# A change to a kernel

A Trainium2 kernel in raw Bass. Each change is traced through the code before it is run; then its result is given, and at the end why.

## The kernel

This version passes the check below. Parts that the changes do not touch are left out, as marked.

~~~python
import concourse.bass as bass
from concourse import mybir
from contextlib import ExitStack
F32 = mybir.dt.float32
BF16 = mybir.dt.bfloat16
F32R = mybir.dt.float32r
ALU = mybir.AluOpType
ACT = mybir.ActivationFunctionType
AX = mybir.AxisListType
P = 128
B, S, D = 2, 4096, 256
H, HD = 16, 16
E, FI = 8, 256
TOK = B * S
KC = D // P
GT = 512
NG = TOK // GT
GPB = S // GT
TPG = GT // P
NT = TOK // P
HEADS = B * H
KB = S // P
QH = S // 2
QSUB = QH // GT
QT = QH // P
BANKS = S // GT
RINGB = 4
MAXIMA = 3 * BANKS // RINGB
AHEAD = 4
SUPERS = 2 * B * H
TERMS = 3 * HD
ROWSM = TERMS + 2
VC = 32
PRING = 16
STB = 3
SLOTS = KB * QSUB
DIVIDE_AT = 14
RING = 2
HELD = 4
ORDER = ((0, 1, 0), (0, 0, 1))
FIRST = 4
SCALE = HD ** -0.5
EPS = 1e-5
CENTER, LOWER, UPPER = 0.36787944117144233, 0.5 - 0.28768207245178085, 0.5
TINY = 1e-8
DMA = 16
def tools(nc, ctx):
    def sb(name, shape, dt):
        return ctx.enter_context(nc.sbuf_tensor(name, shape, dt))
    def pb(name, shape, dt):
        return ctx.enter_context(nc.psum_tensor(name, shape, dt))
    def sem(name):
        return ctx.enter_context(nc.semaphore(name))
# ... lines 54 to 61 left out
        last = nc.tensor.matmul(out, lhs[k][a], rhs[k][b], start=(n == 0), stop=(n == len(terms) - 1))
# ... lines 63 to 71 left out
        w, half = ((0, 0), (1, 0), (1, 1), (0, 1))[part_n]
        for grp in range(2):
            for term in range(3):
                head_rows(nc, c, w, 0, 0, grp, term, half * QH, QH).then_inc(c.first_in[part_n], DMA)
def setup_phase(nc, a, c):
    with ExitStack() as ctx:
        sb, pb, sem = tools(nc, ctx)
        wnat = sb("wnat", [P, 4, KC, D], F32)
        raw = [sb(f"raw{n}", [P, E, KC, FI], F32) for n in range(3)]
        wr = sb("wr", [P, KC, E], F32)
        bq, temp = sb("bq", [P, KC], F32), sb("temp", [P, 1], F32)
        psT = [pb(f"psT{i}", [P, 512], F32) for i in range(2)]
        s_w = sem("w_loaded")
        s_raw = [sem(f"experts_loaded{n}") for n in range(3)]
        s_zero = sem("zeroed")
        s_id = sem("identity_ready")
        s_const = sem("constants_ready")
        s_t = sem("weight_transposed")
        s_high = sem("high_ready")
        s_low = sem("low_ready")
        s_ehigh = sem("expert_high_ready")
        s_small = sem("small_loaded")
        ones = sb("ones", [P, 2 * S // P], F32)
        s_ones = sem("ones_set")
        s_stored = sem("ones_stored")
        block = ctx.enter_context(nc.Block())
        @block.sync
        def _(sp):
            for n, name in enumerate(("Wq", "Wk", "Wv", "Wo")):
                sp.dma_start(wnat[:, n, :, :], a[name].rearrange("(c p) i -> p c i", p=P)).then_inc(s_w, DMA)
            sp.dma_start(bq[:, :], a["bq"].rearrange("(c p) -> p c", p=P), allow_slow_non_contiguous=True).then_inc(s_small, DMA)
            sp.dma_start(c.bk[:, :], a["bk"].rearrange("(c p) -> p c", p=P), allow_slow_non_contiguous=True).then_inc(s_small, DMA)
            sp.dma_start(c.bv[:, :], a["bv"].partition_broadcast(P)).then_inc(s_small, DMA)
            sp.dma_start(c.bo[:, :], a["bo"].partition_broadcast(P)).then_inc(s_small, DMA)
            sp.dma_start(temp[:, :], a["temperature"].partition_broadcast(P)).then_inc(s_small, DMA)
            sp.dma_start(wr[:, :, :], a["Wr"].rearrange("(c p) e -> p c e", p=P)).then_inc(s_small, DMA)
            for n, name in enumerate(("Wg", "Wu", "Wd")):
                sp.dma_start(raw[n][:, :, :, :], a[name].rearrange("e (c p) i -> p e c i", p=P)).then_inc(s_raw[n], DMA)
            sp.wait_ge(s_ones, 1)
            sp.dma_start(c.ones_d.rearrange("r (x f) -> (r x) f", x=P // 2), ones[:, :]).then_inc(s_stored, DMA)
            sp.wait_ge(s_stored, DMA)
        @block.gpsimd
        def _(pool):
            nc.gpsimd.memset(c.ident[:, :], 0.0).then_inc(s_zero, 1)
            nc.gpsimd.memset(c.before[:, :, :], 1.0).then_inc(s_zero, 1)
            nc.gpsimd.memset(ones[:, :], 1.0).then_inc(s_ones, 1)
            pool.wait_ge(s_zero, 2)
            nc.gpsimd.affine_select(out=c.ident[:, :], in_=c.ident[:, :], compare_op=ALU.not_equal, fill=1.0,
                                    base=0, pattern=[[-1, P]], channel_multiplier=1).then_inc(s_id, 1)
            nc.gpsimd.affine_select(out=c.before[:, :, :], in_=c.before[:, :, :], compare_op=ALU.is_gt, fill=0.0,
                                    base=0, pattern=[[1, E], [-1, E]], channel_multiplier=0).then_inc(s_id, 1)
            pool.wait_ge(s_ehigh, 3 * 2)
            nc.gpsimd.tensor_tensor(c.experts[1][:, 2, E - 2:, :, :], raw[2][:, E - 2:, :, :], c.experts[0][:, 2, E - 2:, :, :], ALU.subtract).then_inc(s_id, 1)
        @block.tensor
        def _(pe):
            pe.wait_ge(s_id, 1)
            pe.wait_ge(s_w, 4 * DMA)
            for n in range(4):
                for i in range(KC):
                    u = KC * n + i
                    if u >= 2:
                        pe.wait_ge(s_low, u - 1)
                    for o in range(KC):
                        last = nc.tensor.transpose(psT[u % 2][:, o * P:(o + 1) * P], wnat[:, n, o, i * P:(i + 1) * P], c.ident[:, :])
                    last.then_inc(s_t, 1)
        @block.scalar
        def _(act):
            for u in range(4 * KC):
                act.wait_ge(s_t, u + 1)
                nc.scalar.activation(c.wT[u // KC][0][:, u % KC, :], psT[u % 2][:, 0:D], ACT.Identity,
                                     scale=SCALE if u < KC else 1.0).then_inc(s_high, 1)
            for n in range(3):
                act.wait_ge(s_raw[n], DMA)
                for e0 in (0, E // 2):
                    nc.scalar.activation(c.experts[0][:, n, e0:e0 + E // 2, :, :], raw[n][:, e0:e0 + E // 2, :, :], ACT.Identity).then_inc(s_ehigh, 1)
        @block.vector
        def _(dve):
            for n in range(4):
                for i in range(KC):
                    u = KC * n + i
                    dve.wait_ge(s_high, u + 1)
                    nc.vector.scalar_tensor_tensor(out=c.wT[n][1][:, i, :], in0=psT[u % 2][:, 0:D], scalar=SCALE if n == 0 else 1.0,
                                                   in1=c.wT[n][0][:, i, :].bitcast(F32), op0=ALU.mult, op1=ALU.subtract).then_inc(s_low, 1)
            dve.wait_ge(s_id, 1)
            nc.vector.memset(c.eps[:, :], EPS).then_inc(s_const, 1)
            dve.wait_ge(s_small, 6 * DMA)
            nc.vector.tensor_scalar(c.bqs[:, :], bq[:, :], SCALE, None, ALU.mult).then_inc(s_const, 1)
            nc.vector.reciprocal(c.rtemp[:, :], temp[:, :]).then_inc(s_const, 1)
            nc.vector.tensor_copy(c.wr[0][:, :, :], wr[:, :, :]).then_inc(s_const, 1)
            dve.wait_ge(s_const, 4)
            nc.vector.tensor_tensor(c.wr[1][:, :, :], wr[:, :, :], c.wr[0][:, :, :], ALU.subtract).then_inc(s_const, 1)
            for n in range(3):
                for half, e0 in enumerate((0, E // 2)):
                    e1 = E - 2 if n == 2 and e0 else e0 + E // 2
                    dve.wait_ge(s_ehigh, 2 * n + half + 1)
                    nc.vector.tensor_tensor(c.experts[1][:, n, e0:e1, :, :], raw[n][:, e0:e1, :, :], c.experts[0][:, n, e0:e1, :, :],
                                            ALU.subtract).then_inc(s_const, 1)
MISC = (("x", 0), ("x", 1), ("route", 0), ("q", 0), ("q", 1), ("k", 0), ("k", 1), ("v", 0), ("v", 1))
MISC_AFTER = {1: (0, 1), 2: (2,), 3: (3, 4), 5: (5, 6), 7: (7, 8)}
SPLITS = 2 * KC
LINKS = 25
def token_phase(nc, a, c):
    with ExitStack() as ctx:
        sb, pb, sem = tools(nc, ctx)
        x_in = [sb(f"x_in{i}", [P, TPG, D], F32) for i in range(2)]
        base = [sb(f"base{i}", [P, TPG, D], F32) for i in range(2)]
# ... lines 178 to 180 left out
        gated = [sb(f"gated{i}", [P, GT], F32) for i in range(2)]
        hraw = [sb(f"hraw{i}", [P, GT], F32) for i in range(2)]
        hid = [[sb(f"hid{i}{hl}", [P, KC, GT], F32R) for hl in range(2)] for i in range(2)]
        v_sb = [sb(f"v_sb{i}", [P, 2, D], F32) for i in range(2)]
        stats = sb("stats", [P, TPG, 6], F32)
        mv = sb("mv", [P, TPG, 2], F32)
        std = sb("std", [P, TPG], F32)
        rstd = sb("rstd", [P, TPG], F32)
# ... lines 189 to 195 left out
        down = [pb(f"down{i}", [P, 2, D], F32) for i in range(2)]
# ... lines 197 to 215 left out
        base_init = sem("base_init")
        base_stored = [sem(f"base_stored{i}") for i in range(2)]
        last_base_stored = sem("last_base_stored")
        vchain = sem("vector_chain")
        passed = sem("passed")
        block = ctx.enter_context(nc.Block())
        def rolled(engine, before, body):
            before()
            with engine.Fori(0, NG // 2 - 1) as gg:
                body(2 * gg, 0, False, True)
                body(2 * gg + 1, 1, False, True)
            body(NG - 2, 0, False, False)
            body(NG - 1, 1, True, False)
# ... lines 229 to 231 left out
        def _(sp):
            def load(g, par):
                sp.dma_start(x_in[par][:, :, :], tokens_of(a["x"], g)).then_inc(x_loaded[par], DMA)
            def store_parts(g):
                for u in range(SPLITS):
                    w, half = divmod(u, KC)
                    wait_alone(sp, misc_free, g * len(MISC) + KC + 1 + u + 1, passed)
                    sp.dma_start(c.parts_d[w, :, bass.ds((g // GPB) * D + half * P, P), bass.ds((g % GPB) * GT, GT)].rearrange("r p t -> p r t"),
                                 part[u % 2][:, :, :].bitcast(F32)).then_inc(parts_stored[u % 2], DMA)
            def store_v(g):
                for i in range(2):
                    wait_alone(sp, misc_free, g * len(MISC) + len(MISC) - 1 + i, passed)
                    sp.dma_start(c.v_d[bass.ds(g * GT + 2 * i * P, 2 * P), :].rearrange("(t p) d -> p t d", p=P),
                                 v_sb[i][:, :, :]).then_inc(v_stored[i], DMA)
            def before():
                for i in range(2):
                    sp.sem_inc(base_stored[i], DMA)
                    sp.sem_inc(parts_stored[i], DMA)
                    sp.sem_inc(v_stored[i], DMA)
                load(0, 0)
                load(1, 1)
                store_parts(0)
                store_v(0)
            def body(g, par, last, more):
                if more:
                    sp.wait_ge(xn_done, g + 1)
                    wait_alone(sp, base_init, g + 1, passed)
                    load(g + 2, par)
                if not last:
                    store_parts(g + 1)
                    store_v(g + 1)
                if last:
                    for i in range(2):
                        sp.wait_ge(parts_stored[i], (SPLITS // 2 * NG + 1) * DMA)
                    sp.wait_ge(gu_full, NG * E * KC)
                    first_head(nc, c, (0, 1))
                else:
                    wait_alone(sp, down_used, (g + 1) * E * 2 + 2, passed)
                    sp.dma_start(tokens_of(c.base_d, g), base[par][:, :, :]).then_inc(base_stored[par], DMA)
            rolled(sp, before, body)
            sp.wait_ge(last_base_stored, DMA)
            for i in range(2):
                sp.wait_ge(base_stored[i], (NG // 2 + 1 - i) * DMA)
                sp.wait_ge(parts_stored[i], (SPLITS // 2 * NG + 1) * DMA)
                sp.wait_ge(v_stored[i], (NG + 1) * DMA)
        def pieces(pair, c0=0, cols=None):
            return [[v[:, k, c0:c0 + cols if cols else None] for v in pair] for k in range(KC)]
        def tile_of(pair, t):
            return pieces(pair, t * P, P)
        @block.tensor
        def _(pe):
            def misc_unit(g, par, n, first):
                kind, i = MISC[n]
                if n >= 2 or not first:
                    pe.wait_ge(misc_free, g * len(MISC) + n - 1)
                bank = misc[(par * len(MISC) + n) % 2]
                if kind == "x":
                    pe.wait_ge(xn_done, g + 1)
                    for t in range(TPG):
                        last = nc.tensor.transpose(bank[:, t * P:(t + 1) * P], xn[:, t, i * P:(i + 1) * P], c.ident[:, :])
                elif kind == "route":
                    pe.wait_ge(misc_free, g * len(MISC) + KC)
                    for t in range(TPG):
                        last = product(nc, bank[:, t * E:(t + 1) * E], tile_of(xT[par], t), pieces(c.wr), low_low=True)
                elif kind in "qk":
                    last = product(nc, bank[:, :], pieces(c.wT["qk".index(kind)], i * P, P), pieces(xT[par]))
                else:
                    for j in range(2):
                        last = product(nc, bank[:, j * D:(j + 1) * D], tile_of(xT[par], 2 * i + j), pieces(c.wT[2]))
                last.then_inc(misc_full, 1)
            def expert(w, e, c0, cols):
                return [[v[:, w, e, k, c0:c0 + cols] for v in c.experts] for k in range(KC)]
            def gate_up(g, par, e):
                for half in range(KC):
                    pe.wait_ge(hid_ready, (g * E + e) * KC + half + 1)
                    for w, bank in ((0, gate[half]), (1, up[half])):
                        last = product(nc, bank[:, :], expert(w, e, half * P, P), pieces(xT[par]))
                    last.then_inc(gu_full, 1)
            def down_proj(g, e):
                idx = g * E + e
                pe.wait_ge(hl_ready, idx * KC + KC + 2)
                for hf in range(2):
                    pe.wait_ge(down_used, idx * 2 + hf + 1)
                    for j in range(2):
                        t = 2 * hf + j
                        last = product(nc, down[hf][:, j, :], tile_of(hid[e % 2], t), expert(2, e, 0, D))
                    last.then_inc(down_full, 1)
            def before():
                for n in range(len(MISC)):
                    misc_unit(0, 0, n, True)
            def body(g, par, last, more):
                for e in range(E):
                    gate_up(g, par, e)
                    if e:
                        down_proj(g, e - 1)
                    if not last:
                        for n in MISC_AFTER.get(e, ()):
                            misc_unit(g + 1, 1 - par, n, False)
                down_proj(g, E - 1)
            rolled(pe, before, body)
        @block.scalar
        def _(act):
            def root(g):
                act.wait_ge(stats_done, g + 1)
                nc.scalar.activation(std[:, :], mv[:, :, 1], ACT.Sqrt, bias=c.eps[:, 0:1]).then_inc(std_done, 1)
            def misc_unit(g, par, n):
                kind, i = MISC[n]
                if kind == "route":
                    act.wait_ge(misc_free, g * len(MISC) + n + 1)
                    nc.scalar.activation(rt[:, 1, :, :], rt[:, 0, :, :], ACT.Exp, scale=-1.0).then_inc(exp_given, 1)
                    act.wait_ge(dist_ready, g + 1)
                    nc.scalar.activation(rt[:, 6, :, :], rt[:, 5, :, :], ACT.Exp, scale=-1.0 / 0.1).then_inc(exp_given, 1)
                    nc.scalar.activation(rt[:, 7, :, :], rt[:, 5, :, :], ACT.Exp, scale=-1.0 / 0.3).then_inc(exp_given, 1)
                    return
                if kind == "v":
                    return
                act.wait_ge(misc_full, g * len(MISC) + n + 1)
                bank = misc[(par * len(MISC) + n) % 2]
                if kind == "x":
                    nc.scalar.activation(xT[par][0][:, i, :], bank[:, :], ACT.Identity).then_inc(xh_ready, 1)
                    return
                u = (0 if kind == "q" else KC) + i
                bias = c.bqs if kind == "q" else c.bk
                act.wait_ge(parts_stored[u % 2], (g * (SPLITS // 2) + u // 2 + 1) * DMA)
                nc.scalar.activation(part[u % 2][:, 0, :], bank[:, :], ACT.Identity, bias=bias[:, i:i + 1]).then_inc(high_given, 1)
            def before():
                root(0)
                for n in range(len(MISC)):
                    misc_unit(0, 0, n)
            def body(g, par, last, more):
                for e in range(E):
                    for half in range(KC):
                        act.wait_ge(gu_full, (g * E + e) * KC + half + 1)
                        nc.scalar.activation(gated[half][:, :], gate[half][:, :], ACT.Silu).then_inc(silu_done, 1)
                    for half in range(KC):
                        act.wait_ge(hid_ready, (g * E + e) * KC + half + 1 + 2)
                        nc.scalar.activation(hid[e % 2][0][:, half, :], hraw[half][:, :], ACT.Identity).then_inc(hh_ready, 1)
                    if not last:
                        if e == 0:
                            root(g + 1)
                        for n in MISC_AFTER.get(e, ()):
                            misc_unit(g + 1, 1 - par, n)
            rolled(act, before, body)
        @block.gpsimd
        def _(pool):
            def base_start(g, par):
                pool.wait_ge(x_loaded[par], (g // 2 + 1) * DMA)
                pool.wait_ge(base_stored[par], (g // 2 + 1) * DMA)
                for t in range(TPG):
                    ins = nc.gpsimd.tensor_tensor(base[par][:, t, :], x_in[par][:, t, :], c.bo[:, :], ALU.add)
                ins.then_inc(base_init, 1)
            def before():
                pool.sem_inc(hl_ready, 2)
                base_start(0, 0)
            def body(g, par, last, more):
                for e in range(E):
                    for half in range(KC):
                        pool.wait_ge(hh_ready, (g * E + e) * KC + half + 1)
                        nc.gpsimd.tensor_tensor(hid[e % 2][1][:, half, :], hraw[half][:, :], hid[e % 2][0][:, half, :],
                                                ALU.subtract).then_inc(hl_ready, 1)
                    if e == 0 and not last:
                        base_start(g + 1, 1 - par)
            rolled(pool, before, body)
            pool.wait_ge(down_used, NG * E * 2 + 2)
            pool.dma_start(tokens_of(c.base_d, NG - 1), base[1][:, :, :]).then_inc(last_base_stored, DMA)
        @block.vector
        def _(dve):
            def step(instruction, s, value):
                instruction.then_inc(s, 1)
                dve.wait_ge(s, value)
            def norm(g, par, first):
                dve.wait_ge(x_loaded[par], (g // 2 + 1) * DMA)
                for t in range(TPG):
                    ins = nc.vector.bn_stats(stats[:, t, :], x_in[par][:, t, :])
                ins.then_inc(vchain, 1)
                wait_alone(dve, vchain, g * LINKS + 1, passed)
                for t in range(TPG):
                    ins = nc.vector.bn_aggr(mv[:, t, :], stats[:, t, :])
                ins.then_inc(stats_done, 1)
                dve.wait_ge(std_done, g + 1)
                step(nc.vector.reciprocal(rstd[:, :], std[:, :]), vchain, g * LINKS + 2)
                if not first:
                    dve.wait_ge(misc_free, (g - 1) * len(MISC) + KC)
                for t in range(TPG):
                    ins = nc.vector.tensor_scalar(xn[:, t, :], x_in[par][:, t, :], mv[:, t, 0:1], rstd[:, t:t + 1],
                                                  ALU.subtract, ALU.mult)
                ins.then_inc(xn_done, 1)
            def route(g, par, n):
# ... lines 420 to 425 left out
                def over(v):
                    return v.unsqueeze(2).broadcast_to([P, TPG, E])
                dve.wait_ge(misc_full, g * len(MISC) + n + 1)
                bank = misc[(par * len(MISC) + n) % 2]
                nc.vector.tensor_scalar(z, bank[:, 0:TPG * E].rearrange("p (t e) -> p t e", e=E), c.rtemp[:, 0:1], None,
                                        ALU.mult).then_inc(misc_free, 1)
                dve.wait_ge(exp_given, g * 3 + 1)
                link(nc.vector.tensor_scalar(den, ez, 1.0, None, ALU.add))
                link(nc.vector.reciprocal(inh, den))
                link(nc.vector.tensor_scalar(off, inh, CENTER, None, ALU.subtract))
                nc.vector.scalar_tensor_tensor(out=dist, in0=off, scalar=-1.0, in1=off, op0=ALU.mult, op1=ALU.max).then_inc(dist_ready, 1)
                link(nc.vector.tensor_scalar(zone, inh, UPPER, None, ALU.is_le))
                link(nc.vector.scalar_tensor_tensor(out=zone, in0=inh, scalar=LOWER, in1=zone, op0=ALU.is_ge, op1=ALU.mult))
# ... lines 439 to 464 left out
                return w, rtotal, over, link, count
            def misc_unit(g, par, n):
                kind, i = MISC[n]
                if kind == "x":
                    dve.wait_ge(xh_ready, g * KC + i + 1)
                    nc.vector.tensor_tensor(xT[par][1][:, i, :], misc[(par * len(MISC) + n) % 2][:, :], xT[par][0][:, i, :],
                                            ALU.subtract).then_inc(misc_free, 1)
                elif kind == "route":
                    w, rtotal, over, link, count = route(g, par, n)
                    link(nc.vector.reciprocal(rs[:, 0, :], rtotal))
                    link(nc.vector.tensor_tensor(wts[par][:, :, :], w, over(rs[:, 0, :]), ALU.mult))
                    assert count[0] == LINKS, count
                elif kind in ("q", "k"):
                    u = (0 if kind == "q" else KC) + i
                    bias = c.bqs if kind == "q" else c.bk
                    dve.wait_ge(high_given, g * SPLITS + u + 1)
                    nc.vector.scalar_tensor_tensor(out=part[u % 2][:, 1, :], in0=misc[(par * len(MISC) + n) % 2][:, :], scalar=bias[:, i:i + 1],
                                                   in1=part[u % 2][:, 0, :].bitcast(F32), op0=ALU.add, op1=ALU.subtract).then_inc(misc_free, 1)
                elif kind == "v":
                    dve.wait_ge(misc_full, g * len(MISC) + n + 1)
                    bank = misc[(par * len(MISC) + n) % 2]
                    dve.wait_ge(v_stored[i], (g + 1) * DMA)
                    nc.vector.tensor_tensor(v_sb[i][:, :, :], bank[:, :].rearrange("p (t d) -> p t d", d=D),
                                            c.bv[:, :].unsqueeze(1).broadcast_to([P, 2, D]), ALU.add).then_inc(misc_free, 1)
            def add_expert(g, par, e):
                idx = g * E + e
                dve.wait_ge(down_used, idx * 2 + 2)
                if e == 0:
                    dve.wait_ge(base_init, g + 1)
                for hf in range(2):
                    dve.wait_ge(down_full, idx * 2 + hf + 1)
                    for j in range(2):
                        t = 2 * hf + j
                        ins = nc.vector.scalar_tensor_tensor(out=base[par][:, t, :], in0=down[hf][:, j, :], scalar=wts[par][:, t, e:e + 1],
                                                             in1=base[par][:, t, :], op0=ALU.mult, op1=ALU.add)
                    ins.then_inc(down_used, 1)
            def before():
                dve.sem_inc(hid_ready, 2)
                dve.sem_inc(down_used, 2)
                norm(0, 0, True)
                for n in range(len(MISC)):
                    misc_unit(0, 0, n)
            def body(g, par, last, more):
                for e in range(E):
                    for half in range(KC):
                        dve.wait_ge(silu_done, (g * E + e) * KC + half + 1)
                        dve.wait_ge(hl_ready, (g * E + e) * KC + half + 1)
                        nc.vector.tensor_tensor(hraw[half][:, :], gated[half][:, :], up[half][:, :], ALU.mult).then_inc(hid_ready, 1)
                    if e:
                        add_expert(g, par, e - 1)
                    if not last:
                        if e == 0:
                            norm(g + 1, 1 - par, False)
                        for n in MISC_AFTER.get(e, ()):
                            misc_unit(g + 1, 1 - par, n)
                add_expert(g, par, E - 1)
            rolled(dve, before, body)
def attention_phase(nc, a, c):
    with ExitStack() as ctx:
        sb, pb, sem = tools(nc, ctx)
# ... lines 525 to 567 left out
        QK_LOADS = 2 * 3 * 2
        V_LOADS = 4
        QK_EVERY, V_EVERY = 3, 5
        BLOCK = 2 * QT
        ROW_MOVES = P // BLOCK
        LINKS_M = 4
        SUM_STORES = 2 * QSUB
        ENDH = 2
        READ_PRE, PV_PRE = STB, PRING // QSUB
        block = ctx.enter_context(nc.Block())
# ... lines 578 to 581 left out
        WIDE = STB + 4
# ... lines 583 to 591 left out
        WHEN_IN = {0: (0, 1), QT * RINGB: (2,), QT * BANKS: (3,)}
# ... lines 593 to 608 left out
            def load(n, par, piece):
                w, rest = divmod(QK_LOADS - 1 - piece, QK_LOADS // 2)
                grp, term = divmod(rest, 3)
                head_rows(nc, c, w, par, n, grp, term, 0, S).then_inc(qk_loaded, DMA)
# ... lines 613 to 681 left out
        def _(pool):
            for t in vst:
                nc.gpsimd.memset(t[:, :, HD:HD + 1], 1.0).then_inc(v_cols, 1)
                nc.gpsimd.memset(t[:, :, HD + 1:VC], 0.0).then_inc(v_cols, 1)
            def divide(n):
                wait_alone(pool, sums_stored, ((n + 1) * 2 * SUM_STORES + 1) * DMA, passed)
                nc.gpsimd.dma_start(den[:, :], c.den_d[bass.ds(n, 1), :].rearrange("o (p f) -> (o p) f", p=P)).then_inc(den_in, DMA)
                wait_alone(pool, den_inverted, n + 1, passed)
                nc.gpsimd.dma_start(c.rden_d[bass.ds(n, 1), :].rearrange("o (p f) -> (o p) f", p=P), rden[:, :]).then_inc(rden_stored, DMA)
                nc.gpsimd.dma_start(whole[:, :], c.sums_d[bass.ds(n * HD, HD), :].rearrange("r (x t) -> r x t", t=GT)).then_inc(parts_in, DMA)
                wait_alone(pool, rden_stored, (n + 1) * DMA, passed)
                nc.gpsimd.dma_start(recs[:, :], c.rden_d[bass.ds(n, 1), :].rearrange("o (x t) -> o x t", t=GT).broadcast_to([HD, S // GT, GT])).then_inc(parts_in, DMA)
                wait_alone(pool, parts_in, (n + 1) * 2 * DMA, passed)
                nc.gpsimd.tensor_tensor(whole[:, :], whole[:, :], recs[:, :], ALU.mult).then_inc(divided, 1)
                wait_alone(pool, divided, n + 1, passed)
                nc.gpsimd.dma_start(c.attn_d[bass.ds(n * HD, HD), :].rearrange("r (x t) -> r x t", t=GT), whole[:, :]).then_inc(attn_stored, DMA)
                wait_alone(pool, attn_stored, (n + 1) * DMA, passed)
            for n in range(HEADS):
                divide(n)
# ... lines 701 to 791 left out
            def body(h0, heads, at):
                first, last = at == 0, at + heads == HEADS
                for q in range(2 * heads):
                    s, hf = 2 * h0 + q, q % 2
                    for kb in range(KB):
                        act.wait_ge(pv_done, s * KB + kb + 1)
                        for j in range(QSUB):
                            x = QSUB * kb + j
                            act.wait_ge(st_full, s * SLOTS + x + 1)
                            nc.scalar.activation(pr[:, (QSUB * kb + j) % PRING, :], score_bank(2 * at + q, x), ACT.Exp).then_inc(st_read, 1)
                        if kb == 1 and not (first and q == 0):
                            sums_kept(s - 1)
# ... lines 804 to 890 left out
def output_phase(nc, a, c):
    with ExitStack() as ctx:
        sb, pb, sem = tools(nc, ctx)
        DEEP = 4
        base = [sb(f"o_base{i}", [P, TPG, D], F32) for i in range(DEEP)]
# ... lines 896 to 901 left out
        high_ready = sem("attT_high_ready")
        low_ready = sem("attT_low_ready")
        ob_full = sem("ob_full")
        sum_ready = sem("sum_ready")
        block = ctx.enter_context(nc.Block())
# ... lines 907 to 909 left out
        def _(sp):
            for g in range(GPB):
                i, b, c0 = g % DEEP, 1, g * GT
                if g >= DEEP:
                    sp.wait_ge(low_ready, (g - DEEP + 1) * KC)
                sp.dma_start(attn[i][:, :, :], c.attn_d[b * D:(b + 1) * D, c0:c0 + GT].rearrange("(k p) t -> p k t", p=P)).then_inc(attn_in[i], DMA)
                if g >= DEEP:
                    sp.wait_ge(stored[i], (g // DEEP) * DMA)
                sp.dma_start(base[i][:, :, :], tokens_of(c.base_d, GPB + g)).then_inc(base_in[i], DMA)
            for i in range(DEEP):
                sp.wait_ge(stored[i], (GPB // DEEP) * DMA)
        @block.gpsimd
        def _(pool):
            for g in range(GPB):
                pool.wait_ge(sum_ready, g + 1)
                nc.gpsimd.dma_start(tokens_of(a["out"], GPB + g), base[g % DEEP][:, :, :]).then_inc(stored[g % DEEP], DMA)
        @block.tensor
        def _(pe):
            for g in range(GPB):
                pe.wait_ge(low_ready, (g + 1) * KC)
                if g >= 2:
                    pe.wait_ge(sum_ready, g - 1)
                for t in range(TPG):
                    last = product(nc, ob[g % 2][t // 2][:, t % 2, :], [[v[:, k, t * P:(t + 1) * P] for v in attT[g % 2]] for k in range(KC)],
                                   [[v[:, k, :] for v in c.woT] for k in range(KC)])
                last.then_inc(ob_full, 1)
        @block.scalar
        def _(act):
            for g in range(GPB):
                act.wait_ge(attn_in[g % DEEP], (g // DEEP + 1) * DMA)
                if g >= 2:
                    act.wait_ge(ob_full, g - 1)
                for k in range(KC):
                    nc.scalar.activation(attT[g % 2][0][:, k, :], attn[g % DEEP][:, k, :], ACT.Identity).then_inc(high_ready, 1)
        @block.vector
        def _(dve):
            def low(g):
                if g >= 2:
                    dve.wait_ge(ob_full, g - 1)
                for k in range(KC):
                    dve.wait_ge(high_ready, g * KC + k + 1)
                    nc.vector.tensor_tensor(attT[g % 2][1][:, k, :], attn[g % DEEP][:, k, :], attT[g % 2][0][:, k, :],
                                            ALU.subtract).then_inc(low_ready, 1)
            low(0)
            for g in range(GPB):
                if g + 1 < GPB:
                    low(g + 1)
                dve.wait_ge(ob_full, g + 1)
                dve.wait_ge(base_in[g % DEEP], (g // DEEP + 1) * DMA)
                for i in range(2):
                    ins = nc.vector.tensor_tensor(base[g % DEEP][:, 2 * i:2 * i + 2, :], ob[g % 2][i][:, :, :],
                                                  base[g % DEEP][:, 2 * i:2 * i + 2, :], ALU.add)
                ins.then_inc(sum_ready, 1)
class Kept:
    pass
def layer(nc, x, Wq, bq, Wk, bk, Wv, bv, Wo, bo, Wg, Wu, Wd, Wr, temperature, out):
# ... lines 966 to 968 left out
    c.parts_d = nc.dram_tensor("parts_d", (2, 2, B * D, S), F32, kind="Internal").ap()
    c.sums_d = nc.dram_tensor("sums_d", (B * D, S), F32, kind="Internal").ap()
    c.den_d = nc.dram_tensor("den_d", (HEADS, S), F32, kind="Internal").ap()
    c.rden_d = nc.dram_tensor("rden_d", (HEADS, S), F32, kind="Internal").ap()
    c.attn_d = nc.dram_tensor("attn_d", (B * D, S), F32, kind="Internal").ap()
    c.base_d = nc.dram_tensor("base_d", (TOK, D), F32, kind="Internal").ap()
    c.v_d = nc.dram_tensor("v_d", (TOK, D), F32, kind="Internal").ap()
    c.ones_d = nc.dram_tensor("ones_d", (2, S), F32, kind="Internal").ap()
    with ExitStack() as ctx:
        sb, _, sem = tools(nc, ctx)
        c.first_in = [sem(f"first_head_in{i}") for i in range(FIRST)]
        c.ones_in = sem("ones_in")
        c.ident = sb("ident", [P, P], F32)
        c.woT = [sb(f"woT{hl}", [P, KC, D], F32R) for hl in range(2)]
        with ExitStack() as early_ctx:
# ... lines 984 to 987 left out
            c.before = sb("before", [P, E, E], F32)
            c.bk, c.bqs = (sb(n, [P, KC], F32) for n in ("bk", "bqs"))
            c.bv, c.bo = sb("bv", [P, D], F32), sb("bo", [P, D], F32)
            c.rtemp, c.eps = (sb(n, [P, 1], F32) for n in ("rtemp", "eps"))
            setup_phase(nc, a, c)
            token_phase(nc, a, c)
            attention_phase(nc, a, c)
        output_phase(nc, a, c)
_INS = ["L0_attn_hidden_states", "L0_attn_Wq", "L0_attn_bq", "L0_attn_Wk", "L0_attn_bk", "L0_attn_Wv", "L0_attn_bv", "L0_attn_Wo",
        "L0_attn_bo", "L0_ffn_Wg", "L0_ffn_Wu", "L0_ffn_Wd", "L0_ffn_Wr", "L0_ffn_temperature"]
def kernel(**inputs):
# ... lines 999 to 1003 left out
    for name in _INS:
        arr = _np.ascontiguousarray(inputs[name])
        arrays[f"in_{name}"] = arr
        args.append(nc.dram_tensor(f"in_{name}", arr.shape, mybir.dt.from_np(arr.dtype), kind="ExternalInput").ap())
    args.append(nc.dram_tensor("out_0", (B, S, D), F32, kind="ExternalOutput").ap())
# ... lines 1009 to 1011 left out
~~~

## The check

Each version is built for the chip and then run in the instruction-level simulator with its race detector on. The run must end, and the outputs must be finite and agree with the reference within bounds. A version can fail by a data race, a semaphore race, a deadlock, NaN or inf, wrong values, a read of memory that it has not written, or a refusal by the build. The simulator fills memory that was never written with NaN and refuses most reads of bytes that still belong to an earlier tile.

## Change 1, to the kernel above

~~~diff
--- before.py
+++ after.py
@@ -73,99 +73,8 @@
         for grp in range(2):
             for term in range(3):
                 head_rows(nc, c, w, 0, 0, grp, term, half * QH, QH).then_inc(c.first_in[part_n], DMA)
-def setup_phase(nc, a, c):
-    with ExitStack() as ctx:
-        sb, pb, sem = tools(nc, ctx)
-        wnat = sb("wnat", [P, 4, KC, D], F32)
-        raw = [sb(f"raw{n}", [P, E, KC, FI], F32) for n in range(3)]
-        wr = sb("wr", [P, KC, E], F32)
-        bq, temp = sb("bq", [P, KC], F32), sb("temp", [P, 1], F32)
-        psT = [pb(f"psT{i}", [P, 512], F32) for i in range(2)]
-        s_w = sem("w_loaded")
-        s_raw = [sem(f"experts_loaded{n}") for n in range(3)]
-        s_zero = sem("zeroed")
-        s_id = sem("identity_ready")
-        s_const = sem("constants_ready")
-        s_t = sem("weight_transposed")
-        s_high = sem("high_ready")
-        s_low = sem("low_ready")
-        s_ehigh = sem("expert_high_ready")
-        s_small = sem("small_loaded")
-        ones = sb("ones", [P, 2 * S // P], F32)
-        s_ones = sem("ones_set")
-        s_stored = sem("ones_stored")
-        block = ctx.enter_context(nc.Block())
-        @block.sync
-        def _(sp):
-            for n, name in enumerate(("Wq", "Wk", "Wv", "Wo")):
-                sp.dma_start(wnat[:, n, :, :], a[name].rearrange("(c p) i -> p c i", p=P)).then_inc(s_w, DMA)
-            sp.dma_start(bq[:, :], a["bq"].rearrange("(c p) -> p c", p=P), allow_slow_non_contiguous=True).then_inc(s_small, DMA)
-            sp.dma_start(c.bk[:, :], a["bk"].rearrange("(c p) -> p c", p=P), allow_slow_non_contiguous=True).then_inc(s_small, DMA)
-            sp.dma_start(c.bv[:, :], a["bv"].partition_broadcast(P)).then_inc(s_small, DMA)
-            sp.dma_start(c.bo[:, :], a["bo"].partition_broadcast(P)).then_inc(s_small, DMA)
-            sp.dma_start(temp[:, :], a["temperature"].partition_broadcast(P)).then_inc(s_small, DMA)
-            sp.dma_start(wr[:, :, :], a["Wr"].rearrange("(c p) e -> p c e", p=P)).then_inc(s_small, DMA)
-            for n, name in enumerate(("Wg", "Wu", "Wd")):
-                sp.dma_start(raw[n][:, :, :, :], a[name].rearrange("e (c p) i -> p e c i", p=P)).then_inc(s_raw[n], DMA)
-            sp.wait_ge(s_ones, 1)
-            sp.dma_start(c.ones_d.rearrange("r (x f) -> (r x) f", x=P // 2), ones[:, :]).then_inc(s_stored, DMA)
-            sp.wait_ge(s_stored, DMA)
-        @block.gpsimd
-        def _(pool):
-            nc.gpsimd.memset(c.ident[:, :], 0.0).then_inc(s_zero, 1)
-            nc.gpsimd.memset(c.before[:, :, :], 1.0).then_inc(s_zero, 1)
-            nc.gpsimd.memset(ones[:, :], 1.0).then_inc(s_ones, 1)
-            pool.wait_ge(s_zero, 2)
-            nc.gpsimd.affine_select(out=c.ident[:, :], in_=c.ident[:, :], compare_op=ALU.not_equal, fill=1.0,
-                                    base=0, pattern=[[-1, P]], channel_multiplier=1).then_inc(s_id, 1)
-            nc.gpsimd.affine_select(out=c.before[:, :, :], in_=c.before[:, :, :], compare_op=ALU.is_gt, fill=0.0,
-                                    base=0, pattern=[[1, E], [-1, E]], channel_multiplier=0).then_inc(s_id, 1)
-            pool.wait_ge(s_ehigh, 3 * 2)
-            nc.gpsimd.tensor_tensor(c.experts[1][:, 2, E - 2:, :, :], raw[2][:, E - 2:, :, :], c.experts[0][:, 2, E - 2:, :, :], ALU.subtract).then_inc(s_id, 1)
-        @block.tensor
-        def _(pe):
-            pe.wait_ge(s_id, 1)
-            pe.wait_ge(s_w, 4 * DMA)
-            for n in range(4):
-                for i in range(KC):
-                    u = KC * n + i
-                    if u >= 2:
-                        pe.wait_ge(s_low, u - 1)
-                    for o in range(KC):
-                        last = nc.tensor.transpose(psT[u % 2][:, o * P:(o + 1) * P], wnat[:, n, o, i * P:(i + 1) * P], c.ident[:, :])
-                    last.then_inc(s_t, 1)
-        @block.scalar
-        def _(act):
-            for u in range(4 * KC):
-                act.wait_ge(s_t, u + 1)
-                nc.scalar.activation(c.wT[u // KC][0][:, u % KC, :], psT[u % 2][:, 0:D], ACT.Identity,
-                                     scale=SCALE if u < KC else 1.0).then_inc(s_high, 1)
-            for n in range(3):
-                act.wait_ge(s_raw[n], DMA)
-                for e0 in (0, E // 2):
-                    nc.scalar.activation(c.experts[0][:, n, e0:e0 + E // 2, :, :], raw[n][:, e0:e0 + E // 2, :, :], ACT.Identity).then_inc(s_ehigh, 1)
-        @block.vector
-        def _(dve):
-            for n in range(4):
-                for i in range(KC):
-                    u = KC * n + i
-                    dve.wait_ge(s_high, u + 1)
-                    nc.vector.scalar_tensor_tensor(out=c.wT[n][1][:, i, :], in0=psT[u % 2][:, 0:D], scalar=SCALE if n == 0 else 1.0,
-                                                   in1=c.wT[n][0][:, i, :].bitcast(F32), op0=ALU.mult, op1=ALU.subtract).then_inc(s_low, 1)
-            dve.wait_ge(s_id, 1)
-            nc.vector.memset(c.eps[:, :], EPS).then_inc(s_const, 1)
-            dve.wait_ge(s_small, 6 * DMA)
-            nc.vector.tensor_scalar(c.bqs[:, :], bq[:, :], SCALE, None, ALU.mult).then_inc(s_const, 1)
-            nc.vector.reciprocal(c.rtemp[:, :], temp[:, :]).then_inc(s_const, 1)
-            nc.vector.tensor_copy(c.wr[0][:, :, :], wr[:, :, :]).then_inc(s_const, 1)
-            dve.wait_ge(s_const, 4)
-            nc.vector.tensor_tensor(c.wr[1][:, :, :], wr[:, :, :], c.wr[0][:, :, :], ALU.subtract).then_inc(s_const, 1)
-            for n in range(3):
-                for half, e0 in enumerate((0, E // 2)):
-                    e1 = E - 2 if n == 2 and e0 else e0 + E // 2
-                    dve.wait_ge(s_ehigh, 2 * n + half + 1)
-                    nc.vector.tensor_tensor(c.experts[1][:, n, e0:e1, :, :], raw[n][:, e0:e1, :, :], c.experts[0][:, n, e0:e1, :, :],
-                                            ALU.subtract).then_inc(s_const, 1)
+PAIRS = 3 * E // 2
+RAW_IN = (0, 1, 2, 3, 4, 5) * 2
 MISC = (("x", 0), ("x", 1), ("route", 0), ("q", 0), ("q", 1), ("k", 0), ("k", 1), ("v", 0), ("v", 1))
 MISC_AFTER = {1: (0, 1), 2: (2,), 3: (3, 4), 5: (5, 6), 7: (7, 8)}
 SPLITS = 2 * KC
@@ -182,6 +91,9 @@
         hraw = [sb(f"hraw{i}", [P, GT], F32) for i in range(2)]
         hid = [[sb(f"hid{i}{hl}", [P, KC, GT], F32R) for hl in range(2)] for i in range(2)]
         v_sb = [sb(f"v_sb{i}", [P, 2, D], F32) for i in range(2)]
+        raw_own = [sb(f"raw{i}", [P, 2, KC, FI], F32) for i in range(4)]
+        wr, bq, temp = sb("wr", [P, KC, E], F32), sb("bq", [P, KC], F32), sb("temp", [P, 1], F32)
+        ones = sb("ones", [P, 2 * S // P], F32)
         stats = sb("stats", [P, TPG, 6], F32)
         mv = sb("mv", [P, TPG, 2], F32)
         std = sb("std", [P, TPG], F32)
@@ -216,9 +128,30 @@
         base_init = sem("base_init")
         base_stored = [sem(f"base_stored{i}") for i in range(2)]
         last_base_stored = sem("last_base_stored")
+        w_loaded = [sem(f"weight_loaded{n}") for n in range(4)]
+        small_loaded = sem("small_loaded")
+        raw_loaded = [sem(f"experts_loaded{m}") for m in range(PAIRS)]
+        zeroed = sem("zeroed")
+        ident_ready = sem("identity_ready")
+        before_ready = sem("before_ready")
+        ones_set = sem("ones_set")
+        ones_stored = sem("ones_stored")
+        consts = sem("constants_ready")
+        w_turned = sem("weight_transposed")
+        w_high = sem("weight_high_ready")
+        w_low = sem("weight_low_ready")
+        e_high = sem("expert_high_ready")
+        e_low = sem("expert_low_by_vector")
+        e_low_pool = sem("expert_low_by_pool")
         vchain = sem("vector_chain")
         passed = sem("passed")
         block = ctx.enter_context(nc.Block())
+        raw = raw_own + [t[:, :, :].rearrange("p t d -> p (t d)").rearrange("p (e k i) -> p e k i", e=2, k=KC) for t in (base[1], x_in[1])]
+        wnat = [t[:, :].rearrange("p (c i) -> p c i", i=D) for t in gated + hraw]
+        def split_of(hl, m):
+            return c.experts[hl][:, m % 3, 2 * (m // 3):2 * (m // 3) + 2, :, :]
+        def turned_weight(u):
+            return down[u % 2][:, 0, :]
         def rolled(engine, before, body):
             before()
             with engine.Fori(0, NG // 2 - 1) as gg:
@@ -249,9 +182,30 @@
                     sp.sem_inc(parts_stored[i], DMA)
                     sp.sem_inc(v_stored[i], DMA)
                 load(0, 0)
-                load(1, 1)
+                for n, name in enumerate(("Wq", "Wk", "Wv", "Wo")):
+                    sp.dma_start(wnat[n], a[name].rearrange("(c p) i -> p c i", p=P)).then_inc(w_loaded[n], DMA)
+                sp.dma_start(wr[:, :, :], a["Wr"].rearrange("(c p) e -> p c e", p=P)).then_inc(small_loaded, DMA)
+                sp.dma_start(temp[:, :], a["temperature"].partition_broadcast(P)).then_inc(small_loaded, DMA)
+                sp.dma_start(bq[:, :], a["bq"].rearrange("(c p) -> p c", p=P), allow_slow_non_contiguous=True).then_inc(small_loaded, DMA)
+                sp.dma_start(c.bk[:, :], a["bk"].rearrange("(c p) -> p c", p=P), allow_slow_non_contiguous=True).then_inc(small_loaded, DMA)
+                sp.dma_start(c.bv[:, :], a["bv"].partition_broadcast(P)).then_inc(small_loaded, DMA)
+                sp.dma_start(c.bo[:, :], a["bo"].partition_broadcast(P)).then_inc(small_loaded, DMA)
+                for m in range(PAIRS):
+                    before_it = RAW_IN[:m].count(RAW_IN[m])
+                    if before_it:
+                        held = max(p for p in range(m) if RAW_IN[p] == RAW_IN[m])
+                        if held % 3 == 2:
+                            sp.wait_ge(e_low_pool, held // 3 + 1)
+                        else:
+                            sp.wait_ge(e_low, 2 * (held // 3) + held % 3 + 1)
+                    e0 = 2 * (m // 3)
+                    sp.dma_start(raw[RAW_IN[m]][:, :, :, :], a[("Wg", "Wu", "Wd")[m % 3]][e0:e0 + 2, :, :].rearrange("e (c p) i -> p e c i", p=P)).then_inc(raw_loaded[m], DMA)
+                sp.wait_ge(ones_set, 1)
+                sp.dma_start(c.ones_d.rearrange("r (x f) -> (r x) f", x=P // 2), ones[:, :]).then_inc(ones_stored, DMA)
                 store_parts(0)
                 store_v(0)
+                sp.wait_ge(e_low_pool, PAIRS // 3)
+                load(1, 1)
             def body(g, par, last, more):
                 if more:
                     sp.wait_ge(xn_done, g + 1)
@@ -269,6 +223,7 @@
                     wait_alone(sp, down_used, (g + 1) * E * 2 + 2, passed)
                     sp.dma_start(tokens_of(c.base_d, g), base[par][:, :, :]).then_inc(base_stored[par], DMA)
             rolled(sp, before, body)
+            sp.wait_ge(ones_stored, DMA)
             sp.wait_ge(last_base_stored, DMA)
             for i in range(2):
                 sp.wait_ge(base_stored[i], (NG // 2 + 1 - i) * DMA)
@@ -316,9 +271,30 @@
                         t = 2 * hf + j
                         last = product(nc, down[hf][:, j, :], tile_of(hid[e % 2], t), expert(2, e, 0, D))
                     last.then_inc(down_full, 1)
+            def turn_weight(n):
+                pe.wait_ge(w_loaded[n], DMA)
+                for i in range(KC):
+                    u = KC * n + i
+                    if u >= 2:
+                        pe.wait_ge(w_low, u - 1)
+                    for o in range(KC):
+                        last = nc.tensor.transpose(turned_weight(u)[:, o * P:(o + 1) * P], wnat[n][:, o, i * P:(i + 1) * P], c.ident[:, :])
+                    last.then_inc(w_turned, 1)
             def before():
-                for n in range(len(MISC)):
+                pe.wait_ge(ident_ready, 1)
+                turn_weight(0)
+                misc_unit(0, 0, 0, True)
+                misc_unit(0, 0, 1, True)
+                turn_weight(1)
+                turn_weight(2)
+                turn_weight(3)
+                pe.wait_ge(consts, 5)
+                for n in range(2, len(MISC)):
+                    if n == 3:
+                        pe.wait_ge(w_low, 4 * KC)
                     misc_unit(0, 0, n, True)
+                pe.wait_ge(e_low, PAIRS // 3 * 2)
+                pe.wait_ge(e_low_pool, PAIRS // 3)
             def body(g, par, last, more):
                 for e in range(E):
                     gate_up(g, par, e)
@@ -354,10 +330,33 @@
                 bias = c.bqs if kind == "q" else c.bk
                 act.wait_ge(parts_stored[u % 2], (g * (SPLITS // 2) + u // 2 + 1) * DMA)
                 nc.scalar.activation(part[u % 2][:, 0, :], bank[:, :], ACT.Identity, bias=bias[:, i:i + 1]).then_inc(high_given, 1)
+            def weight_high(n):
+                for u in (KC * n, KC * n + 1):
+                    act.wait_ge(w_turned, u + 1)
+                    nc.scalar.activation(c.wT[n][0][:, u % KC, :], turned_weight(u), ACT.Identity, scale=SCALE if n == 0 else 1.0).then_inc(w_high, 1)
+            def experts_high(ms):
+                for m in ms:
+                    act.wait_ge(raw_loaded[m], DMA)
+                    nc.scalar.activation(split_of(0, m), raw[RAW_IN[m]][:, :, :, :], ACT.Identity).then_inc(e_high, 1)
             def before():
+                act.wait_ge(consts, 1)
+                weight_high(0)
                 root(0)
-                for n in range(len(MISC)):
-                    misc_unit(0, 0, n)
+                misc_unit(0, 0, 0)
+                misc_unit(0, 0, 1)
+                weight_high(1)
+                weight_high(2)
+                weight_high(3)
+                experts_high((0, 1))
+                act.wait_ge(consts, 5)
+                misc_unit(0, 0, 2)
+                experts_high((2, 3))
+                misc_unit(0, 0, 3)
+                misc_unit(0, 0, 4)
+                experts_high((4, 5, 6))
+                misc_unit(0, 0, 5)
+                misc_unit(0, 0, 6)
+                experts_high(range(7, PAIRS))
             def body(g, par, last, more):
                 for e in range(E):
                     for half in range(KC):
@@ -382,7 +381,20 @@
                 ins.then_inc(base_init, 1)
             def before():
                 pool.sem_inc(hl_ready, 2)
+                nc.gpsimd.memset(c.ident[:, :], 0.0).then_inc(zeroed, 1)
+                nc.gpsimd.memset(c.before[:, :, :], 1.0).then_inc(zeroed, 1)
+                nc.gpsimd.memset(ones[:, :], 1.0).then_inc(ones_set, 1)
+                pool.wait_ge(zeroed, 2)
+                nc.gpsimd.affine_select(out=c.ident[:, :], in_=c.ident[:, :], compare_op=ALU.not_equal, fill=1.0,
+                                        base=0, pattern=[[-1, P]], channel_multiplier=1).then_inc(ident_ready, 1)
+                nc.gpsimd.affine_select(out=c.before[:, :, :], in_=c.before[:, :, :], compare_op=ALU.is_gt, fill=0.0,
+                                        base=0, pattern=[[1, E], [-1, E]], channel_multiplier=0).then_inc(before_ready, 1)
+                pool.wait_ge(small_loaded, 6 * DMA)
                 base_start(0, 0)
+                for m in range(2, PAIRS, 3):
+                    pool.wait_ge(e_high, m + 1)
+                    nc.gpsimd.tensor_tensor(split_of(1, m), raw[RAW_IN[m]][:, :, :, :], split_of(0, m).bitcast(F32), ALU.subtract).then_inc(e_low_pool, 1)
+                pool.wait_ge(e_low, PAIRS // 3 * 2)
             def body(g, par, last, more):
                 for e in range(E):
                     for half in range(KC):
@@ -399,7 +411,7 @@
             def step(instruction, s, value):
                 instruction.then_inc(s, 1)
                 dve.wait_ge(s, value)
-            def norm(g, par, first):
+            def norm_stats(g, par):
                 dve.wait_ge(x_loaded[par], (g // 2 + 1) * DMA)
                 for t in range(TPG):
                     ins = nc.vector.bn_stats(stats[:, t, :], x_in[par][:, t, :])
@@ -408,6 +420,7 @@
                 for t in range(TPG):
                     ins = nc.vector.bn_aggr(mv[:, t, :], stats[:, t, :])
                 ins.then_inc(stats_done, 1)
+            def norm(g, par, first):
                 dve.wait_ge(std_done, g + 1)
                 step(nc.vector.reciprocal(rstd[:, :], std[:, :]), vchain, g * LINKS + 2)
                 if not first:
@@ -486,6 +499,15 @@
                     dve.wait_ge(v_stored[i], (g + 1) * DMA)
                     nc.vector.tensor_tensor(v_sb[i][:, :, :], bank[:, :].rearrange("p (t d) -> p t d", d=D),
                                             c.bv[:, :].unsqueeze(1).broadcast_to([P, 2, D]), ALU.add).then_inc(misc_free, 1)
+            def weight_low(n):
+                for u in (KC * n, KC * n + 1):
+                    dve.wait_ge(w_high, u + 1)
+                    nc.vector.scalar_tensor_tensor(out=c.wT[n][1][:, u % KC, :], in0=turned_weight(u), scalar=SCALE if n == 0 else 1.0,
+                                                   in1=c.wT[n][0][:, u % KC, :].bitcast(F32), op0=ALU.mult, op1=ALU.subtract).then_inc(w_low, 1)
+            def experts_low(ms):
+                for m in ms:
+                    dve.wait_ge(e_high, m + 1)
+                    nc.vector.tensor_tensor(split_of(1, m), raw[RAW_IN[m]][:, :, :, :], split_of(0, m).bitcast(F32), ALU.subtract).then_inc(e_low, 1)
             def add_expert(g, par, e):
                 idx = g * E + e
                 dve.wait_ge(down_used, idx * 2 + 2)
@@ -501,9 +523,28 @@
             def before():
                 dve.sem_inc(hid_ready, 2)
                 dve.sem_inc(down_used, 2)
+                nc.vector.memset(c.eps[:, :], EPS).then_inc(consts, 1)
+                norm_stats(0, 0)
+                weight_low(0)
                 norm(0, 0, True)
-                for n in range(len(MISC)):
+                misc_unit(0, 0, 0)
+                misc_unit(0, 0, 1)
+                dve.wait_ge(small_loaded, 6 * DMA)
+                nc.vector.tensor_copy(c.wr[0][:, :, :], wr[:, :, :]).then_inc(consts, 1)
+                nc.vector.tensor_scalar(c.bqs[:, :], bq[:, :], SCALE, None, ALU.mult).then_inc(consts, 1)
+                nc.vector.reciprocal(c.rtemp[:, :], temp[:, :]).then_inc(consts, 1)
+                dve.wait_ge(consts, 4)
+                nc.vector.tensor_tensor(c.wr[1][:, :, :], wr[:, :, :], c.wr[0][:, :, :], ALU.subtract).then_inc(consts, 1)
+                weight_low(1)
+                weight_low(2)
+                weight_low(3)
+                experts_low((0, 1))
+                dve.wait_ge(before_ready, 1)
+                misc_unit(0, 0, 2)
+                experts_low((3, 4))
+                for n in range(3, len(MISC)):
                     misc_unit(0, 0, n)
+                experts_low((6, 7, 9, 10))
             def body(g, par, last, more):
                 for e in range(E):
                     for half in range(KC):
@@ -514,6 +555,7 @@
                         add_expert(g, par, e - 1)
                     if not last:
                         if e == 0:
+                            norm_stats(g + 1, 1 - par)
                             norm(g + 1, 1 - par, False)
                         for n in MISC_AFTER.get(e, ()):
                             misc_unit(g + 1, 1 - par, n)
@@ -989,7 +1031,6 @@
             c.bk, c.bqs = (sb(n, [P, KC], F32) for n in ("bk", "bqs"))
             c.bv, c.bo = sb("bv", [P, D], F32), sb("bo", [P, D], F32)
             c.rtemp, c.eps = (sb(n, [P, 1], F32) for n in ("rtemp", "eps"))
-            setup_phase(nc, a, c)
             token_phase(nc, a, c)
             attention_phase(nc, a, c)
         output_phase(nc, a, c)
~~~

### Trace

1. The diff, in order.
- `setup_phase` goes, with its block, its `s_*` semaphores and its tiles `wnat`, `raw`, `psT` and `ones`; `PAIRS = 12` and `RAW_IN` arrive.
- Token phase tiles: four `raw_own`, plus `wr`, `bq`, `temp`, `ones`.
- New semaphores, and views: `raw[4]` is `base[1]`, `raw[5]` is `x_in[1]`, `wnat` is `gated` and `hraw`, `turned_weight` is `down`.
- SP loads the weights in `before`; `load(1, 1)` moves to its end; the `ones_stored` wait comes after `rolled`.
- PE, ACT, Pool and DVE preludes interleave weight turning, expert splits and group 0. `norm` is cut in two.
- The `setup_phase` call goes.

2. Space. Kept, in bytes: `ident` 512, `woT` 4096, experts 98304, q/k/v weights 12288, router pair 128, `before` 256, biases 2064, scalars 8: 117656, taking the unseen shapes from their uses. Token: `x_in` and `base` 16384, `xn` 4096, `xT` 16384, `part` 8192, `gated` and `hraw` 8192, `hid` 16384, `v_sb` 4096, `raw_own` 16384, the small new tiles 332, statistics 160: 90604. The sum is 208260. The Trainium skill's SBUF page gives about 208 KiB usable, so about 4,600 remain for the unseen routing tiles. `rt` is 128 bytes per row with at least 8 rows, `wts` 256, and a pairwise [4,8,8] tile would be 1024. A fit is likely, but the total is not closed. PSUM gains no tile.

3. Shapes. `base[1]` has 4*256 = 1024 elements per partition, and e=2, k=2, i=256 is 1024. `gated` has 512 = 2*256. Both views are legal. Pool touches only SBUF. DVE takes one PSUM input, `turned_weight(u)`, beside an SBUF one.

4. Do reloads of `raw` overrun readers? m=6 waits `e_low` 1 (m=0), m=7 waits 2 (m=1), m=8 waits `e_low_pool` 1 (m=2), m=9 waits `e_low` 3, m=10 waits 4, m=11 waits `e_low_pool` 2 (m=5). DVE runs 0,1,3,4,6,7,9,10, giving counts 1 to 8; Pool runs 2,5,8,11. Each count names the right reader, and each reader waited on `e_high` m+1, so ACT's read is covered.

5. Handing the borrowed tiles back. `x_in[1]` holds m=5 and 11, both Pool's; `load(1, 1)` waits `e_low_pool` 4. `base[1]` holds 4 and 10, both DVE's; Pool's `base_start(1, 1)` follows `pool.wait_ge(e_low, PAIRS // 3 * 2)`, that is 8. Both are ordered.

6. `gated` and `hraw` as `wnat`: ACT first writes `gated[0]` after `gu_full` 1, from a PE matmul behind all the transposes; the TensorE page says matmuls complete in program order. DVE writes `hraw` after `silu_done`. Closed.

7. `down` as transpose target: u=2 waits `w_low` 1, u=7 waits 6. ACT reads bank u%2 after `w_turned`, DVE after `w_high`, so the two never share a bank at once. The preset `down_used` lets the first down projection through, but PE has already passed `w_low` 8. Closed.

8. Can the preludes cycle? ACT `weight_high(0)` needs only `eps` and PE's first turn. DVE does `norm_stats`, `weight_low(0)`, then `norm` after `root(0)`. PE `misc_unit` 0 and 1 need `xn_done`; u=2 and 3 need `w_low` 1 and 2, already given. DVE reaches `consts` 5 before `weight_low(1)`. Experts 0 and 1 precede route on both engines. ACT's route needs `misc_free` 3 and `dist_ready`, both from DVE's route.

9. The middle: DVE's m=4 needs `e_high` 5, after ACT's units 3 and 4. PE unit 4 waits `misc_free` 3, given by route, so DVE's unit 3 is not needed. ACT's unit 5 needs `parts_stored[0]` 32, hence SP past m=11, hence Pool's m=5, `e_high` 6, which ACT gives before unit 5. SP's store u=0 then needs `misc_free` 4, given by DVE's unit 3 after m=4. No cycle.

10. The end: ACT 7 to 11 need loads already issued; DVE's last four need `e_high` up to 11; Pool's m=11 needs 12. SP's `store_v` needs `misc_free` 8 and 9, given before DVE's last splits. Then `e_low_pool` reaches 4, and `load(1, 1)` feeds `norm_stats(1, 1)`. PE's waits, `e_low` 8 and `e_low_pool` 4, cover all splits, high ones too through `e_high` 12.

11. Constants. `bv`, `bo`, `bk`: all six small DMAs, 96, are awaited by Pool and DVE; ACT gets them through `consts` 5. `consts` has DVE increments alone: `eps` is the first, and `consts` 4 covers the next three before `wr[1]`. `before` has `before_ready`; `ident` has `ident_ready` on PE. `mv` reaches DVE through `std_done`, which ACT gives after `stats_done`. `vchain` still totals 25 links. Semaphore waits here have one incrementing engine, or one DMA set awaited whole.

12. `ones_d`: previously stored and awaited within setup. Now it is issued after `ones_set` and awaited only after `rolled`. Does anything in the token block read it earlier? `first_head(nc, c, (0, 1))` runs before that wait, and part of it is left out, as is the place that raises `c.ones_in`. Its printed lines move only `head_rows` into `first_in`. A reader there would come before that wait; a reader in the attention block is closed by the wait. The printed lines show no early reader.

13. Weighing: no fault follows from the printed lines. The open risks are the unseen reader of `ones_d` and the tight space. The riskiest new access is the reuse of `base[1]` by `base_start(1, 1)`, closed by `pool.wait_ge(e_low, PAIRS // 3 * 2)`. The forecast is a pass, with a data race over `ones_d` as the likeliest alternative.

Verdict before the run: it passes the check (chance of passing: 73 in 100).

### Result

The version passed the check. It also gave the right result on a Trainium2 chip.

## Why change 1 passed

A near version deadlocked:

~~~text
DeadlockException: Deadlock detected!
simulate(): machine quiescent with 45 timeline(s) still parked — deadlock:
  core 0 I-2745: parked on SemWait { wait: SyncWait { sync_type: semaphore, id: 116, ant_name: Some("parts_stored0"), wait_mode: sem_ge_imm, wait_value: Some(32), wait_reg: None }, receive_overhead_ns: 8 }
  core 0 I-3366: parked on SemWait { wait: SyncWait { sync_type: semaphore, id: 157, ant_name: Some("expert_high_ready"), wait_mode: sem_ge_imm, wait_value: Some(9), wait_reg: None }, receive_overhead_ns: 35 }
[cut]
~~~

From that version to this one:

~~~diff
--- before.py
+++ after.py
@@ -75,5 +75,5 @@
                 head_rows(nc, c, w, 0, 0, grp, term, half * QH, QH).then_inc(c.first_in[part_n], DMA)
 PAIRS = 3 * E // 2
-RAW_IN = (0, 1, 2, 3, 4, 5, 0, 1, 2, 3, 4, 0)
+RAW_IN = (0, 1, 2, 3, 4, 5) * 2
 MISC = (("x", 0), ("x", 1), ("route", 0), ("q", 0), ("q", 1), ("k", 0), ("k", 1), ("v", 0), ("v", 1))
 MISC_AFTER = {1: (0, 1), 2: (2,), 3: (3, 4), 5: (5, 6), 7: (7, 8)}
@@ -201,10 +201,10 @@
                     e0 = 2 * (m // 3)
                     sp.dma_start(raw[RAW_IN[m]][:, :, :, :], a[("Wg", "Wu", "Wd")[m % 3]][e0:e0 + 2, :, :].rearrange("e (c p) i -> p e c i", p=P)).then_inc(raw_loaded[m], DMA)
-                sp.wait_ge(e_low_pool, 2)
-                load(1, 1)
                 sp.wait_ge(ones_set, 1)
                 sp.dma_start(c.ones_d.rearrange("r (x f) -> (r x) f", x=P // 2), ones[:, :]).then_inc(ones_stored, DMA)
                 store_parts(0)
                 store_v(0)
+                sp.wait_ge(e_low_pool, PAIRS // 3)
+                load(1, 1)
             def body(g, par, last, more):
                 if more:
~~~

The riskiest place is the last expert load, m=11. ACT's unit 5 waits for `parts_stored[0]` at 32, the preset 16 plus SP's store u=0, and `store_parts(0)` follows the load loop on SP. Every reload wait must therefore be met before ACT's unit 5.

`RAW_IN = (0, 1, 2, 3, 4, 5) * 2` ensures this. m=11 waits for `e_low_pool` 2, which is Pool's m=5. That needs `e_high` 6, given by `experts_high((4, 5, 6))` before unit 5.

In the near version m=11 took slot 0, last held by m=6, so SP waited for `e_low` 5. DVE gives that in `experts_low((6, 7, 9, 10))`, after unit 5, which needs `high_given` 3 from ACT's unit 5. That closes the cycle. The message fits: `parts_stored0` at 32 is likely ACT's wait, and `expert_high_ready` at 9 is Pool's m=8, ACT having given 7.

Since m=11 now sits in `x_in[1]`, `load(1, 1)` must wait for `e_low_pool` 4. Placed before the stores, that wait would close a like cycle through Pool's m=8 (not run); it now follows them. The rule comes from the code's wait counts and the message.

The trace in hindsight. The forecast was right. Step 9 decided it: "hence SP past m=11, hence Pool's m=5, `e_high` 6, which ACT gives before unit 5" is the exact chain that the near version breaks. Step 4 supplies its counts, and they recount correctly.

Step 13 named the reuse of `base[1]` as the riskiest access; the near run shows the order of SP's reload waits and stores to be the more fragile place.

The result settles step 2's open space total (the build fits) and, for the simulator's race detector, step 12's doubt over `ones_d`. Step 12 rested on left-out lines, step 2 partly on unseen tile shapes, and steps 8 to 11 partly on the cut parts of `route` and `wait_alone`.

To carry over. When loads and stores share one in-order issuing queue and staging slots are reused, trace for each reload which engine frees the slot, and whether that engine must first pass a step that waits for a store queued behind the reload.
